# A change to a kernel

A Trainium2 kernel in Tile for eight cores. Each change is traced through the code before it is run; then its result is given, and at the end why.

## The inputs

From the reference program:

~~~python
kernel_name = 'mk_xattn_ffn_d1_seqx_r8_701e8e'
~~~

The reference program's inputs, by name, type and shape, before any split over the cores:

~~~text
x: bfloat16 [4, 256, 256]
ctx_2048: bfloat16 [4, 256, 256]
mask_BxS2_ff1: bfloat16 [4, 256]
L0_xattn_Wq: bfloat16 [256, 256]
L0_xattn_bq: bfloat16 [256]
L0_xattn_Wk: bfloat16 [256, 256]
L0_xattn_bk: bfloat16 [256]
L0_xattn_Wv: bfloat16 [256, 256]
L0_xattn_bv: bfloat16 [256]
L0_xattn_Wqf: bfloat16 [64, 16]
L0_xattn_Wkf: bfloat16 [64, 16]
L0_xattn_Wo: bfloat16 [256, 256]
L0_xattn_bo: bfloat16 [256]
L0_ffn_gate_w: bfloat16 [256, 8]
L0_ffn_w1: bfloat16 [8, 256, 1024]
L0_ffn_b1: bfloat16 [8, 1024]
L0_ffn_w2: bfloat16 [8, 1024, 256]
L0_ffn_b2: bfloat16 [8, 256]
L0_ffn_wd: bfloat16 [8, 256, 32]
L0_ffn_wu: bfloat16 [8, 32, 256]
L0_ffn_sw1: bfloat16 [256, 1024]
L0_ffn_sb1: bfloat16 [1024]
L0_ffn_sw2: bfloat16 [1024, 256]
L0_ffn_sb2: bfloat16 [256]
L0_ffn_swd: bfloat16 [256, 32]
L0_ffn_swu: bfloat16 [32, 256]
~~~

## The kernel

This version passes the check below.

~~~python
import numpy as np
import ml_dtypes
from concourse import mybir
from concourse.masks import make_identity
F32 = mybir.dt.float32
BF = mybir.dt.bfloat16
ALU = mybir.AluOpType
ACT = mybir.ActivationFunctionType
ALL = ("core_a", "core_b", "hbm")
PAIR = ("core_a", "core_b")
GROUPS = [list(range(8))]
CAP = 160
NS = 2 * CAP
NA = 128
NB = NS - NA
def input_shard_spec():
    spec = {
        "x": (PAIR, "hbm", None),
        "ctx_2048": (PAIR, None, None),
        "mask_BxS2_ff1": (PAIR, None),
    }
    for n in ("w1", "w2", "wd", "wu"):
        spec["L0_ffn_" + n] = (ALL, None, None)
    for n in ("b1", "b2"):
        spec["L0_ffn_" + n] = (ALL, None)
    return spec
def _const_b():
    p = np.arange(128)
    center = np.concatenate([np.eye(256) - 1.0 / 256, np.full((256, 1), 1.0 / 256)], axis=1)
    tri = (p[:, None] <= p[None, :]).astype(np.float64)
    slot = np.where(np.arange(NS) < CAP, np.arange(NS) + 1, CAP - 1 - np.arange(NS))
    iota = np.broadcast_to(slot[None, :], (128, NS))
    ipart = np.stack([slot[0:128], slot[128:256], np.tile(slot[256:320], 2)], axis=1)
    eps = np.zeros((128, 8, 17))
    hi = float(np.float32(1e-8).astype(ml_dtypes.bfloat16))
    eps[0, :, 16] = hi
    eps[1, :, 16] = 1e-8 - hi
    return np.concatenate([center[0:128], center[128:256], tri, iota, eps.reshape(128, 136), ipart], axis=1).astype(ml_dtypes.bfloat16)
def kernel(tc, ins, outs):
    nc = tc.nc
    W = {k.replace("L0_xattn_", "").replace("L0_ffn_", ""): v for k, v in ins.items()}
    cb_d = nc.inline_tensor(_const_b(), name="cst_b")
    with tc.sbuf_pool(name="sb", bufs=1) as sb, tc.psum_pool(name="psp", bufs=8) as pp:
        def T(shape, dt, name):
            return sb.tile(shape, dt, name=name)
        comm = dict(
            every=T([128, 8, 256], BF, "every"),
            oh=T([128, 8, 2], BF, "oh"),
            sown=T([128, 8, 1], F32, "sown"),
            yA=T([128, 8, 256], BF, "yAall"),
            yB=T([128, 8, 256], BF, "yBall"),
            yC=T([128, 9, 256], BF, "yCall"),
            ofull=T([128, 8, 256], BF, "ofull"),
        )
        ET = mybir.EngineType
        warm = T([128, 512], BF, "warm")
        nc.vector.memset(warm[:], 0.0)
        ident = T([128, 128], BF, "ident")
        eps = T([128, 1], F32, "eps")
        nc.gpsimd.memset(eps[:], 1e-5)
        scr = T([128, 2], F32, "scr")
        nc.scalar.activation(out=scr[:, 0:1], in_=eps[:], func=ACT.Sqrt)
        with (
            tc.collective(replica_groups=GROUPS, shared_outs=[v[:] for v in comm.values()], sems=12) as cc,
            tc.manual_schedule(engines={ET.PE, ET.Activation, ET.DVE, ET.Pool, ET.SP}),
        ):
            _body(tc, nc, ins, outs[0], W, cb_d, sb, pp, T, comm, cc, warm, eps, scr, ident)
def _body(tc, nc, ins, out, W, cb_d, sb, pp, T, comm, cc, warm, eps, scr, ident):
    every, oh, sown = comm["every"], comm["oh"], comm["sown"]
    yAall, yBall, yCall, ofull = comm["yA"], comm["yB"], comm["yC"], comm["ofull"]
    PE, DVE, SC, PL = nc.tensor, nc.vector, nc.scalar, nc.gpsimd
    def ps(name, dt=F32):
        return pp.tile([128, 512 if dt == F32 else 1024], dt, tag="ps", name=name)
    def bcast(sem, dst, src, **kw):
        cc.remote_dma_broadcast_einops(dst[:], src[:], remote_sem=cc.sems[sem], **kw)
        cc.wait_inc(cc.sems[sem], 16, acquire=[dst[:]])
    AG = dict(repeat="R p f -> S p R f")
    A2A = dict(rearrange="R p S f -> S p R f")
    cb = T([128, 514 + 128 + NS + 139], BF, "cb")
    ctx = T([128, 2, 256], BF, "ctx")
    x = T([128, 256], BF, "x")
    wk = T([128, 2, 256], BF, "wk")
    wq = T([128, 2, 256], BF, "wq")
    wv = T([128, 2, 256], BF, "wv")
    wo = T([128, 2, 256], BF, "wo")
    wf = T([64, 2, 16], BF, "wf")
    bk = T([128, 2], BF, "bk")
    bq = T([128, 2], BF, "bq")
    boc = T([128, 2], BF, "boc")
    msk = T([128, 2], BF, "msk")
    gw = T([128, 2, 8], BF, "gw")
    w1 = T([128, 2, 1024], BF, "w1")
    w2 = T([128, 8, 256], BF, "w2")
    b1 = T([128, 8], BF, "b1")
    b1z = T([128, 1024], BF, "b1z")
    sw1 = T([128, 2, 1024], BF, "sw1")
    sw2 = T([128, 8, 256], BF, "sw2")
    sb1 = T([128, 8], BF, "sb1")
    bvz = T([128, 256], BF, "bvz")
    wd = T([128, 2, 128], BF, "wd")
    wu = T([128, 256], BF, "wu")
    swd = T([128, 2, 128], BF, "swd")
    swu = T([128, 256], BF, "swu")
    Z = T([128, 2, 8, 128], BF, "Z")
    def two(a):
        return a.rearrange("(t p) d -> p t d", p=128)
    def col(a):
        return a.rearrange("(t p) -> p t", p=128)
    ones3 = T([128, 192], BF, "ones3")
    ones = ones3[:, 0:128]
    make_identity(nc, ident[:])
    DVE.memset(Z[:], 0.0)
    DVE.memset(bvz[:], 0.0)
    hd = T([128, NS], BF, "hd")
    hsd = T([128, 128], BF, "hsd")
    for t in (b1z, swd, wd, swu, wu):
        DVE.memset(t[:], 0.0)
    DVE.memset(ones3[:], 1.0)
    ebase = T([128, 8], F32, "ebase")
    DVE.memset(ebase[:], float(np.e))
    for o, i in (
        (ctx[:], two(ins["ctx_2048"][0, :, :])),
        (wk[:], two(W["Wk"][:, :])),
        (wf[:, 0, :], W["Wkf"][:, :]),
        (wf[:, 1, :], W["Wqf"][:, :]),
        (x[:], ins["x"][0, :, :]),
        (wv[:], two(W["Wv"][:, :])),
        (wq[:], two(W["Wq"][:, :])),
        (cb[:], cb_d[:, :]),
        (wo[:], two(W["Wo"][:, :])),
        (bvz[0:1, :], W["bv"][:].unsqueeze(0)),
        (sw1[:], two(W["sw1"][:, :])),
    ):
        nc.sync.dma_start(out=o, in_=i)
    for o, i in (
        (bk[:], col(W["bk"][:])),
        (msk[:], col(ins["mask_BxS2_ff1"][0, :])),
        (bq[:], col(W["bq"][:])),
        (boc[:], col(W["bo"][:])),
        (gw[:], two(W["gate_w"][:, :])),
    ):
        PL.dma_start(out=o, in_=i)
    msk32 = T([128, 2], F32, "msk32")
    PL.tensor_copy(out=msk32[:], in_=msk[:])
    vext = T([128, 2, 16, 17], BF, "vext")
    PL.tensor_copy(out=vext[:, :, :, 16], in_=msk[:].unsqueeze(2).to_broadcast([128, 2, 16]))
    id32 = T([128, 128], F32, "id32")
    PL.tensor_copy(out=id32[:], in_=ident[:])
    for t in (hd, hsd):
        PL.memset(t[:], 0.0)
        PL.memset(t[32:33, :], 1.0)
    for o, i in (
        (b1z[0:1, :], W["b1"][0, :].unsqueeze(0)),
        (sb1[:], col(W["sb1"][:])),
        (swd[:, :, 0:32], two(W["swd"][:, :])),
        (w1[:], two(W["w1"][0, :, :])),
        (wd[:, :, 0:32], two(W["wd"][0, :, :])),
        (b1[:], col(W["b1"][0, :])),
        (w2[:], two(W["w2"][0, :, :])),
        (wu[0:32, :], W["wu"][0, :, :]),
        (wu[32:33, :], W["b2"][0, :].unsqueeze(0)),
        (sw2[:], two(W["sw2"][:, :])),
        (swu[0:32, :], W["swu"][:, :]),
        (swu[32:33, :], W["sb2"][:].unsqueeze(0)),
    ):
        nc.sync.dma_start(out=o, in_=i)
    def fill(n, cols=512):
        wm = ps("warm_ps")
        for _ in range(n):
            PE.matmul(wm[:, 0:cols], lhsT=warm[:, 0:128], rhs=warm[:, 0:cols], start=True, stop=True)
    fill(4)
    cen = [cb[:, 0:257], cb[:, 257:514]]
    tri = cb[:, 514:642]
    iota = cb[:, 642:642 + NS]
    epsr = cb[:, 642 + NS:778 + NS]
    ipart = cb[:, 778 + NS:781 + NS]
    def tpose4(w, name):
        t = ps("tp_" + name, BF)
        for a in range(2):
            for b in range(2):
                PE.transpose(t[:, b * 256 + a * 128:b * 256 + a * 128 + 128], w[:, a, b * 128:(b + 1) * 128], ident[:])
        o = T([128, 2, 256], BF, "T_" + name)
        DVE.tensor_copy(out=o[:], in_=t[:, 0:512].rearrange("p (a b) -> p a b", a=2))
        return o
    def tpose2(src, name):
        t = ps("tp_" + name, BF)
        for i in range(2):
            PE.transpose(t[:, i * 128:(i + 1) * 128], src[:, i * 128:(i + 1) * 128], ident[:])
        o = T([128, 2, 128], BF, "T_" + name)
        DVE.tensor_copy(out=o[:], in_=t[:, 0:256].rearrange("p (a b) -> p a b", a=2))
        return o
    def stats(src, name):
        st = T([128, 6], F32, name + "_st")
        DVE.bn_stats(out=st[:], in_=src)
        mv = T([128, 2], F32, name + "_mv")
        DVE.bn_aggr(out=mv[:], in_=st[:])
        sd = T([128, 1], F32, name + "_sd")
        SC.activation(out=sd[:], in_=mv[:, 1:2], func=ACT.Sqrt, bias=eps[:])
        rs = T([128, 1], F32, name + "_rs")
        return mv, sd, rs
    def zfill(k, cp):
        zf = Z[0:64, k].rearrange("p a b -> p (a b)")
        diag = zf[:, 0:1008].rearrange("p (a b) -> p a b", b=144)[:, :, 0:16]
        cp(out=diag, in_=wf[:, k, :].unsqueeze(1).to_broadcast([64, 7, 16]))
        cp(out=Z[0:64, k, 7, 112:128], in_=wf[:, k, :])
    def bd_mm(k):
        t = ps("bd_ps", BF)
        for h in range(8):
            PE.matmul(t[:, h * 64:(h + 1) * 64], lhsT=Z[:, k, h, :], rhs=ident[:, 0:64], is_transpose=True, start=True, stop=True)
        return t
    def relu(o, i, eng):
        if eng is SC:
            SC.activation(out=o, in_=i, func=ACT.Relu)
        else:
            DVE.tensor_scalar(out=o, in0=i, scalar1=0.0, scalar2=None, op0=ALU.max)
    def bias(o, i, b, eng):
        if eng is SC:
            SC.activation(out=o, in_=i, func=ACT.Identity, bias=b)
        else:
            DVE.tensor_scalar(out=o, in0=i, scalar1=b, scalar2=None, op0=ALU.add)
    def tp(w, name):
        t = ps("tp_" + name, BF)
        for a in range(2):
            for b in range(2):
                PE.transpose(t[:, b * 256 + a * 128:b * 256 + a * 128 + 128], w[:, a, b * 128:(b + 1) * 128], ident[:])
        return t
    def tpe(t, name):
        o = T([128, 2, 256], BF, "T_" + name)
        DVE.tensor_copy(out=o[:], in_=t[:, 0:512].rearrange("p (a b) -> p a b", a=2))
        return o
    zfill(0, SC.copy)
    tp_ctx = tp(ctx, "ctx")
    ctxT = tpe(tp_ctx, "ctx")
    tp_wk = tp(wk, "wk")
    wkT = tpe(tp_wk, "wk")
    zfill(1, SC.copy)
    bd0_ps = bd_mm(0)
    bdk = T([128, 512], BF, "bd0")
    SC.copy(out=bdk[:], in_=bd0_ps[:, 0:512])
    mv1 = T([128, 2], F32, "ln1_mv")
    st1 = T([128, 6], F32, "ln1_st")
    DVE.bn_stats(out=st1[:], in_=x[:])
    DVE.bn_aggr(out=mv1[:], in_=st1[:])
    kT = T([128, 2, 256], BF, "kT")
    for o in range(2):
        t = ps("kt")
        for i in range(2):
            PE.matmul(t[:, 0:256], lhsT=wkT[:, i, o * 128:(o + 1) * 128], rhs=ctxT[:, i, :], start=i == 0, stop=i == 1)
        bias(kT[:, o, :], t[:, 0:256], bk[:, o:o + 1], DVE if o else SC)
    sd1 = T([128, 1], F32, "ln1_sd")
    rs1 = T([128, 1], F32, "ln1_rs")
    SC.activation(out=sd1[:], in_=mv1[:, 1:2], func=ACT.Sqrt, bias=eps[:])
    bd1_ps = bd_mm(1)
    tp_wv = tp(wv, "wv")
    DVE.reciprocal(out=rs1[:], in_=sd1[:])
    xn = T([128, 256], BF, "xn")
    DVE.tensor_scalar(out=xn[:], in0=x[:], scalar1=mv1[:, 0:1], scalar2=rs1[:], op0=ALU.subtract, op1=ALU.mult)
    wvT = tpe(tp_wv, "wv")
    kp = T([128, 2, 1024], BF, "kp")
    def keyfeat(n, g, eng):
        t = ps("kp_ps")
        PE.matmul(t[:, 0:512], lhsT=kT[:, g, n * 128:(n + 1) * 128], rhs=bdk[:], start=True, stop=True)
        relu(kp[:, n, g * 512:(g + 1) * 512], t[:, 0:512], eng)
    keyfeat(0, 0, SC)
    keyfeat(1, 0, DVE)
    keyfeat(0, 1, SC)
    keyfeat(1, 1, SC)
    tp_xn = ps("tp_xn", BF)
    for i in range(2):
        PE.transpose(tp_xn[:, i * 128:(i + 1) * 128], xn[:, i * 128:(i + 1) * 128], ident[:])
    tp_wq = tp(wq, "wq")
    xnT = T([128, 2, 128], BF, "T_xn")
    DVE.tensor_copy(out=xnT[:], in_=tp_xn[:, 0:256].rearrange("p (a b) -> p a b", a=2))
    wqT = tpe(tp_wq, "wq")
    for n in range(2):
        t = ps("v_ps")
        o = t[:, 0:256]
        PE.matmul(o, lhsT=ones, rhs=bvz[:], start=True, stop=False)
        for i in range(2):
            PE.matmul(o, lhsT=ctxT[:, i, n * 128:(n + 1) * 128], rhs=wvT[:, i, :], start=False, stop=i == 1)
        vo, vi = vext[:, n, :, 0:16], o.rearrange("p (a b) -> p a b", a=16)
        if n:
            DVE.tensor_scalar(out=vo, in0=vi, scalar1=msk[:, n:n + 1], scalar2=None, op0=ALU.mult)
        else:
            SC.activation(out=vo, in_=vi, func=ACT.Copy, scale=msk32[:, n:n + 1])
    bdq = T([128, 512], BF, "bd1")
    DVE.tensor_copy(out=bdq[:], in_=bd1_ps[:, 0:512])
    qT = T([128, 2, 128], BF, "qT")
    for o in range(2):
        t = ps("qt")
        for i in range(2):
            PE.matmul(t[:, 0:128], lhsT=wqT[:, i, o * 128:(o + 1) * 128], rhs=xnT[:, i, :], start=i == 0, stop=i == 1)
        bias(qT[:, o, :], t[:, 0:128], bq[:, o:o + 1], SC)
    qp = T([128, 8, 128], BF, "qp")
    def queryfeat(g, eng):
        t = ps("qp_ps")
        for j in range(4):
            PE.matmul(t[:, j * 128:(j + 1) * 128], lhsT=bdq[:, j * 128:(j + 1) * 128], rhs=qT[:, g, :], start=True, stop=True)
        relu(qp[:, g * 4:(g + 1) * 4, :], t[:, 0:512].rearrange("p (a b) -> p a b", a=4), eng)
    kv = [ps("kv0"), ps("kv1")]
    kvhi = T([128, 2, 136], BF, "kvhi")
    kvlo = T([128, 2, 136], BF, "kvlo")
    for b in range(2):
        for j in range(4):
            p = b * 4 + j
            for n in range(2):
                PE.matmul(kv[b][:, j * 34:(j + 1) * 34], lhsT=kp[:, n, p * 128:(p + 1) * 128], rhs=vext[:, n, 2 * p:2 * p + 2, :].rearrange("p a b -> p (a b)"), start=n == 0, stop=n == 1)
    for b in range(2):
        DVE.tensor_copy(out=kvhi[:, b, :], in_=kv[b][:, 0:136])
    queryfeat(0, SC)
    queryfeat(1, DVE)
    for b in range(2):
        DVE.tensor_tensor(out=kvlo[:, b, :], in0=kv[b][:, 0:136], in1=kvhi[:, b, :], op=ALU.subtract)
    t = ps("tp_xT", BF)
    for i in range(2):
        PE.transpose(t[:, i * 128:(i + 1) * 128], x[:, i * 128:(i + 1) * 128], ident[:])
    xT = T([128, 2, 128], BF, "T_xT")
    SC.copy(out=xT[:], in_=t[:, 0:256].rearrange("p (a b) -> p a b", a=2))
    gwc_ps = ps("gwc_ps")
    for i in range(2):
        for o in range(2):
            PE.matmul(gwc_ps[:, i * 8:(i + 1) * 8], lhsT=cen[o][:, i * 128:(i + 1) * 128], rhs=gw[:, o, :], start=o == 0, stop=o == 1)
    gwhl = T([128, 2, 16], BF, "gwhl")
    gwv = gwc_ps[:, 0:16].rearrange("p (a b) -> p a b", a=2)
    woT = T([128, 2, 257], BF, "woTc")
    for g in range(2):
        t = ps("wo_ps")
        for o in range(2):
            PE.matmul(t[:, 0:257], lhsT=wo[:, o, g * 128:(g + 1) * 128], rhs=cen[o], start=o == 0, stop=o == 1)
        SC.copy(out=woT[:, g, :], in_=t[:, 0:257])
    DVE.tensor_copy(out=gwhl[:, :, 0:8], in_=gwv)
    DVE.tensor_tensor(out=gwhl[:, :, 8:16], in0=gwv, in1=gwhl[:, :, 0:8], op=ALU.subtract)
    nm = [ps("num_ps0"), ps("num_ps1")]
    for t in nm:
        PE.matmul(t[:, 0:136], lhsT=ones, rhs=epsr, start=True, stop=False)
    for kvx in (kvhi, kvlo):
        for b in range(2):
            for j in range(4):
                for hh in range(2):
                    p = b * 4 + j
                    rows = slice(64 * hh, 64 * hh + 64)
                    PE.matmul(nm[hh][:, p * 17:p * 17 + 17], lhsT=qp[rows, p, :], rhs=kvx[rows, b, j * 34 + hh * 17:j * 34 + hh * 17 + 17], start=False, stop=p == 7 and kvx is kvlo)
    g2_ps = ps("g2_ps")
    for i in range(2):
        for k in range(2):
            for o in range(2):
                PE.matmul(g2_ps[:, i * 8:(i + 1) * 8], lhsT=wo[:, o, i * 128:(i + 1) * 128], rhs=gwhl[:, o, k * 8:(k + 1) * 8], start=k + o == 0, stop=k + o == 2)
    g2 = T([128, 16], F32, "g2")
    SC.copy(out=g2[:], in_=g2_ps[:, 0:16])
    lg_ps = ps("lg_ps")
    x1_ps = ps("x1_ps")
    for i in range(2):
        PE.matmul(x1_ps[:, 0:257], lhsT=xT[:, i, :], rhs=cen[i], start=i == 0, stop=False)
        PE.matmul(x1_ps[:, 0:257], lhsT=boc[:, i:i + 1].to_broadcast([128, 128]), rhs=cen[i], start=False, stop=False)
    def lg_early():
        for i in range(2):
            for k in range(2):
                PE.matmul(lg_ps[:, 0:8], lhsT=xT[:, i, :], rhs=gwhl[:, i, k * 8:(k + 1) * 8], start=i + k == 0, stop=False)
                PE.matmul(lg_ps[:, 0:8], lhsT=boc[:, i:i + 1].to_broadcast([128, 128]), rhs=gwhl[:, i, k * 8:(k + 1) * 8], start=False, stop=False)
    rden = T([128, 2, 8], F32, "rden")
    attn = T([128, 256], F32, "attn")
    attnv = attn[:].rearrange("p (j h c) -> p j h c", h=2, c=16)
    attnT = T([128, 2, 128], BF, "attnT")
    attnT32 = T([128, 2, 128], F32, "attnT32")
    for hh in range(2):
        nv = nm[hh][:, 0:136].rearrange("p (h c) -> p h c", c=17)
        DVE.reciprocal(out=rden[:, hh, :], in_=nv[:, :, 16])
    for hh in range(2):
        nv = nm[hh][:, 0:136].rearrange("p (h c) -> p h c", c=17)
        DVE.tensor_tensor(out=attnv[:, :, hh, :], in0=nv[:, :, 0:16], in1=rden[:, hh, :].unsqueeze(2).to_broadcast([128, 8, 16]), op=ALU.mult)
    at = []
    for g in range(2):
        t = ps("at_ps")
        PE.transpose(t[:, 0:128], attn[:, g * 128:(g + 1) * 128], id32[:])
        at.append(t)
    SC.copy(out=attnT[:, 0, :], in_=at[0][:, 0:128])
    DVE.tensor_copy(out=attnT[:, 1, :], in_=at[1][:, 0:128])
    lg_early()
    for g in range(2):
        PE.matmul(x1_ps[:, 0:257], lhsT=attnT[:, g, :], rhs=woT[:, g, :], start=False, stop=g == 1)
    DVE.tensor_copy(out=attnT32[:, 0, :], in_=at[0][:, 0:128])
    SC.copy(out=attnT32[:, 1, :], in_=at[1][:, 0:128])
    for i in range(2):
        PE.matmul(lg_ps[:, 0:8], lhsT=attnT32[:, i, :], rhs=g2[:, i * 8:(i + 1) * 8], start=False, stop=i == 1)
    sq = T([128, 256], BF, "sq")
    ssq = T([128, 1], F32, "ssq")
    SC.activation(out=sq[:], in_=x1_ps[:, 0:256], func=ACT.Square, accum_out=ssq[:])
    sd2 = T([128, 1], F32, "sd2")
    SC.activation(out=sd2[:], in_=ssq[:], func=ACT.Sqrt, bias=eps[:], scale=1.0 / 256)
    rs2 = T([128, 1], F32, "rs2")
    mx = T([128, 8], F32, "mx")
    mcol = T([128, 1], F32, "mcol")
    DVE.tensor_copy(out=mcol[:], in_=x1_ps[:, 256:257])
    DVE.max(out=mx[:], in_=lg_ps[:, 0:8])
    pay = T([128, 8, 2], BF, "pay")
    xn2 = T([128, 256], BF, "xn2")
    DVE.reciprocal(out=rs2[:], in_=sd2[:])
    DVE.tensor_tensor(out=pay[:], in0=lg_ps[:, 0:8].unsqueeze(2).to_broadcast([128, 8, 2]), in1=mx[:, 0:2].unsqueeze(1).to_broadcast([128, 8, 2]), op=ALU.is_equal)
    bcast(0, oh, pay, **A2A)
    SC.activation(out=xn2[:], in_=x1_ps[:, 0:256], func=ACT.Copy, scale=rs2[:])
    x1 = T([128, 256], F32, "x1")
    SC.activation(out=x1[:], in_=x1_ps[:, 0:256], func=ACT.Identity, bias=mcol[:])
    for f in range(2):
        cols = slice(f * 128, f * 128 + 128)
        cc.remote_dma_broadcast_einops(every[:, :, cols], xn2[:, cols], remote_sem=cc.sems[1 + 6 * f], **AG)
        cc.wait_inc(cc.sems[1 + 6 * f], 16, acquire=[every[:, :, cols]])
    SC.activation(out=scr[:, 1:2], in_=sd2[:], func=ACT.Gelu)
    dl = T([128, 8], F32, "dl")
    DVE.tensor_scalar(out=dl[:], in0=lg_ps[:, 0:8], scalar1=mx[:, 0:1], scalar2=rs2[:], op0=ALU.subtract, op1=ALU.mult)
    ex = T([128, 8], F32, "ex")
    PL.tensor_tensor(out=ex[:], in0=ebase[:], in1=dl[:], op=ALU.pow)
    GR = [(0, NA, 4), (NA, NB, 2)]
    hps = {}
    def prefill(gi, q):
        o, n, grp = GR[gi]
        t = hps[gi, q] = ps("h_ps")
        for j in range(grp):
            i = q * grp + j
            PE.matmul(t[:, j * n:(j + 1) * n], lhsT=b1z[:, i * 128:(i + 1) * 128], rhs=ones3[:, 0:n], start=j == 0, stop=False)
    prefill(0, 0)
    prefill(0, 1)
    fill(1)
    xn2T = tpose2(xn2, "xn2")
    fill(1)
    hs = T([128, 8, 128], BF, "hs")
    hs_ps = {}
    def up_mm(q, js):
        if q not in hs_ps:
            hs_ps[q] = ps("hs_ps")
        for j in js:
            i = q * 4 + j
            for c in range(2):
                PE.matmul(hs_ps[q][:, j * 128:(j + 1) * 128], lhsT=sw1[:, c, i * 128:(i + 1) * 128], rhs=xn2T[:, c, :], start=c == 0, stop=c == 1)
    def up_act(q):
        for j in range(4):
            i = q * 4 + j
            SC.activation(out=hs[:, i, :], in_=hs_ps[q][:, j * 128:(j + 1) * 128], func=ACT.Gelu, bias=sb1[:, i:i + 1])
    cum_ps = ps("cum_ps")
    ohf = oh[:].rearrange("p r k -> p (r k)")
    PE.matmul(cum_ps[:, 0:16], lhsT=tri, rhs=ohf, start=True, stop=False)
    for d in range(1, 8):
        PE.matmul(cum_ps[:, 2 * d:16], lhsT=ones, rhs=ohf[:, 0:16 - 2 * d], start=False, stop=d == 7)
    cumv = cum_ps[:, 0:16].rearrange("p (r k) -> p r k", k=2)
    wc = T([128, 8, 2], F32, "wcum")
    DVE.tensor_tensor(out=wc[:], in0=cumv, in1=oh[:], op=ALU.mult)
    s2 = T([128, 8, 1], F32, "s2")
    DVE.tensor_tensor(out=s2[:, :, 0], in0=wc[:, :, 0], in1=wc[:, :, 1], op=ALU.subtract)
    bcast(2, sown, s2, **A2A)
    up_mm(0, range(4))
    up_act(0)
    up_mm(1, range(4))
    up_act(1)
    PM = T([128, 8, NS], BF, "PM")
    xd = T([128, 2, NS], BF, "xd")
    sx = T([128, 1], F32, "sx")
    rsx = T([128, 1], F32, "rsx")
    sp = T([128, 2, 8], BF, "sp")
    for r in range(8):
        DVE.tensor_scalar(out=PM[:, r, :], in0=iota, scalar1=s2[:, r, :], scalar2=None, op0=ALU.is_equal)
        if r == 3:
            DVE.reduce_sum(out=sx[:], in_=ex[:], axis=mybir.AxisListType.X)
        if r == 4:
            DVE.reciprocal(out=rsx[:], in_=sx[:])
        if r == 5:
            DVE.tensor_scalar(out=sp[:, 1, :], in0=ex[:], scalar1=rsx[:], scalar2=None, op0=ALU.mult)
    DVE.tensor_copy(out=sp[:, 0, :], in_=sown[:, :, 0])
    xd_ps = [ps("xd_ps0"), ps("xd_ps1")]
    def dispatch(f, rs):
        for r in rs:
            PE.matmul(xd_ps[f][:, 0:NS], lhsT=every[:, r, f * 128:(f + 1) * 128], rhs=PM[:, r, :], start=r == 0, stop=r == 7)
    hsd_ps = ps("hsd_ps")
    for c in range(2):
        PE.matmul(hsd_ps[:, 0:128], lhsT=swd[:, c, :], rhs=xn2T[:, c, :], start=c == 0, stop=c == 1)
    SC.activation(out=hsd[0:32, :], in_=hsd_ps[0:32, 0:128], func=ACT.Gelu)
    dispatch(0, range(4))
    dispatch(1, range(2))
    dispatch(0, range(4, 6))
    dispatch(1, range(2, 3))
    dispatch(0, range(6, 8))
    dispatch(1, range(3, 4))
    sp_ps = ps("sp_ps", BF)
    spT = T([16, 128], BF, "spT")
    PE.transpose(sp_ps[0:16, 0:128], sp[:].rearrange("p k e -> p (k e)"), ident[:])
    dispatch(1, range(4, 8))
    spb = T([128, 2, 8, 128], BF, "spb")
    SC.copy(out=xd[:, 0, :], in_=xd_ps[0][:, 0:NS])
    SC.copy(out=spT[:], in_=sp_ps[0:16, 0:128])
    sp_d = nc.dram_tensor("sp_scratch", [16, 128], BF)
    nc.sync.dma_start(out=sp_d[:, :], in_=spT[:])
    nc.sync.dma_start(out=spb[:].rearrange("p k e t -> p (k e t)"), in_=sp_d[:, :].rearrange("k t -> (k t)").unsqueeze(0).to_broadcast([128, 2048]))
    DVE.tensor_copy(out=xd[:, 1, :], in_=xd_ps[1][:, 0:NS])
    base = T([128, 256], F32, "base")
    def shared_down():
        sh_ps = ps("sh_ps")
        for i in range(8):
            PE.matmul(sh_ps[:, 0:256], lhsT=hs[:, i, :], rhs=sw2[:, i, :], start=i == 0, stop=False)
        PE.matmul(sh_ps[:, 0:256], lhsT=hsd[:], rhs=swu[:], start=False, stop=True)
        DVE.scalar_tensor_tensor(out=base[:], in0=sh_ps[:, 0:256], scalar=0.2, in1=x1[:], op0=ALU.mult, op1=ALU.add)
    PT = []
    for k in range(3):
        d = T([128, 8 if k < 2 else 4, 128], BF, "PT%d" % k)
        PT.append(d)
    spbv = spb[:].rearrange("p k (e two) t -> p k two e t", two=2)
    def retmat(k):
        if k < 2:
            DVE.scalar_tensor_tensor(out=PT[k][:], in0=spb[:, 0], scalar=ipart[:, k:k + 1], in1=spb[:, 1], op0=ALU.is_equal, op1=ALU.mult)
            return
        for w in range(2):
            h = slice(64 * w, 64 * w + 64)
            DVE.scalar_tensor_tensor(out=PT[k][h], in0=spbv[h, 0, w], scalar=ipart[h, k:k + 1], in1=spbv[h, 1, w], op0=ALU.is_equal, op1=ALU.mult)
    hsb = [T([128, 8, NA], BF, "hA"), T([128, 8, NB], BF, "hB")]
    def up_half(gi, q, c):
        o, n, grp = GR[gi]
        for j in range(grp):
            i = q * grp + j
            PE.matmul(hps[gi, q][:, j * n:(j + 1) * n], lhsT=w1[:, c, i * 128:(i + 1) * 128], rhs=xd[:, c, o:o + n], start=False, stop=j == grp - 1 and c == 1)
        if c:
            SC.activation(out=hsb[gi][:, q * grp:(q + 1) * grp, :], in_=hps[gi, q][:, 0:grp * n].rearrange("p (a b) -> p a b", a=grp), func=ACT.Gelu)
    def up(gi, q):
        o, n, grp = GR[gi]
        t = ps("h_ps")
        for j in range(grp):
            i = q * grp + j
            for c in range(2):
                PE.matmul(t[:, j * n:(j + 1) * n], lhsT=w1[:, c, i * 128:(i + 1) * 128], rhs=xd[:, c, o:o + n], start=c == 0, stop=c == 1)
        for j in range(grp):
            i = q * grp + j
            SC.activation(out=hsb[gi][:, i, :], in_=t[:, j * n:(j + 1) * n], func=ACT.Gelu, bias=b1[:, i:i + 1])
    def down(name):
        gi = int(name != "A")
        so = 64 if name == "C" else 0
        lo = 64 if name == "C" else 0
        t = ps("y_ps")
        PE.matmul(t[:, 0:256], lhsT=hd[:, GR[gi][0] + so:GR[gi][0] + so + 128], rhs=wu[:], start=True, stop=False)
        for i in range(8):
            PE.matmul(t[:, 0:256], lhsT=hsb[gi][:, i, so:so + 128], rhs=w2[:, i, :], start=False, stop=i == 7)
        y = T([128, 256], BF, "y" + name)
        (DVE.tensor_copy if name == "A" else SC.copy)(out=y[lo:128, :], in_=t[lo:128, 0:256])
        ys[name] = y[lo:128, :]
    ys = {}
    def send():
        for arm in tc.SwitchCoreId([mybir.EngineType.Pool], n=128):
            odd = arm.logical % 2
            for k, (dst, whole, src) in enumerate((
                (yAall[:], yAall[:], ys["A"]),
                (yBall[:], yBall[:], ys["B"]),
                (yCall[64 * odd:64 * odd + 64, 1 - odd:9 - odd, :], yCall[:], ys["C"]),
            )):
                cc.remote_dma_broadcast_einops(dst, src, remote_sem=cc.sems[3 + k], **AG)
                cc.wait_inc(cc.sems[3 + k], 16, acquire=[whole])
    for c in range(2):
        for q in range(2):
            up_half(0, q, c)
    hd_ps = ps("hd_ps")
    for c in range(2):
        PE.matmul(hd_ps[:, 0:NS], lhsT=wd[:, c, :], rhs=xd[:, c, :], start=c == 0, stop=c == 1)
    SC.activation(out=hd[0:32, :], in_=hd_ps[0:32, 0:NS], func=ACT.Gelu)
    for q in range(4):
        up(1, q)
    down("A")
    retmat(0)
    retmat(1)
    retmat(2)
    down("B")
    down("C")
    shared_down()
    send()
    c_ps = [ps("c_ps0"), ps("c_ps1")]
    fin = T([128, 256], BF, "fin")
    for k, src in enumerate((yAall[:], yBall[:], yCall[:, 1:9:2, :])):
        for f in range(2):
            cols = slice(f * 128, f * 128 + 128)
            for e in range(4 if k == 2 else 8):
                PE.matmul(c_ps[f][:, 0:128], lhsT=PT[k][:, e, :], rhs=src[:, e, cols], start=k + e == 0, stop=k == 2 and e == 3)
            if k == 2:
                DVE.tensor_tensor(out=fin[:, cols], in0=c_ps[f][:, 0:128], in1=base[:, cols], op=ALU.add)
    ov = out[:, :, :].flatten().rearrange("(r p f) -> p r f", r=8, p=128)
    lo = 0
    for f, n in enumerate((16, 32, 40, 40)):
        rows = slice(lo, lo + n)
        lo += n
        cc.remote_dma_broadcast_einops(ofull[rows], fin[rows], remote_sem=cc.sems[8 + f], **AG)
        cc.wait_inc(cc.sems[8 + f], 16, acquire=[ofull[rows]])
        nc.sync.dma_start(out=ov[rows], in_=ofull[rows])
~~~

## The check

Each version is built for the chip and then run in the instruction-level simulator with its race detector on. The run must end, and the outputs must be finite and agree with the reference within bounds. A version can fail by a data race, a semaphore race, a deadlock, NaN or inf, wrong values, a read of memory that it has not written, or a refusal by the build. The simulator fills memory that was never written with NaN and refuses most reads of bytes that still belong to an earlier tile. Tile gives a tile its slot at its first write; tiles of one tag take their slots in the order in which the code first writes them, while other ready work may be reordered; a deadlock over slots is found when the kernel is built.

## Change 1, to the kernel above

~~~diff
--- before.py
+++ after.py
@@ -106,6 +106,10 @@
         return a.rearrange("(t p) d -> p t d", p=128)
     def col(a):
         return a.rearrange("(t p) -> p t", p=128)
+    def pcol(t, w):
+        return t[:].rearrange("(j w c) t -> w j c t", w=2, c=16)[w]
+    def psrc(a, w):
+        return a[:].rearrange("(w t j c) -> w j c t", w=2, t=2, j=4)[w]
     ones3 = T([128, 192], BF, "ones3")
     ones = ones3[:, 0:128]
     make_identity(nc, ident[:])
@@ -133,9 +137,11 @@
     ):
         nc.sync.dma_start(out=o, in_=i)
     for o, i in (
-        (bk[:], col(W["bk"][:])),
+        (pcol(bk, 0), psrc(W["bk"], 0)),
+        (pcol(bk, 1), psrc(W["bk"], 1)),
         (msk[:], col(ins["mask_BxS2_ff1"][0, :])),
-        (bq[:], col(W["bq"][:])),
+        (pcol(bq, 0), psrc(W["bq"], 0)),
+        (pcol(bq, 1), psrc(W["bq"], 1)),
         (boc[:], col(W["bo"][:])),
         (gw[:], two(W["gate_w"][:, :])),
     ):
@@ -174,14 +180,6 @@
     iota = cb[:, 642:642 + NS]
     epsr = cb[:, 642 + NS:778 + NS]
     ipart = cb[:, 778 + NS:781 + NS]
-    def tpose4(w, name):
-        t = ps("tp_" + name, BF)
-        for a in range(2):
-            for b in range(2):
-                PE.transpose(t[:, b * 256 + a * 128:b * 256 + a * 128 + 128], w[:, a, b * 128:(b + 1) * 128], ident[:])
-        o = T([128, 2, 256], BF, "T_" + name)
-        DVE.tensor_copy(out=o[:], in_=t[:, 0:512].rearrange("p (a b) -> p a b", a=2))
-        return o
     def tpose2(src, name):
         t = ps("tp_" + name, BF)
         for i in range(2):
@@ -218,18 +216,20 @@
             SC.activation(out=o, in_=i, func=ACT.Identity, bias=b)
         else:
             DVE.tensor_scalar(out=o, in0=i, scalar1=b, scalar2=None, op0=ALU.add)
-    def tp(w, name):
+    def tp(w, name, heads=True):
         t = ps("tp_" + name, BF)
         for a in range(2):
             for b in range(2):
-                PE.transpose(t[:, b * 256 + a * 128:b * 256 + a * 128 + 128], w[:, a, b * 128:(b + 1) * 128], ident[:])
+                o = t[:, b * 256:(b + 1) * 256]
+                o = o.rearrange("p (j w c) -> p w j c", w=2, c=16)[:, a] if heads else o[:, a * 128:(a + 1) * 128]
+                PE.transpose(o, w[:, a, b * 128:(b + 1) * 128], ident[:])
         return t
     def tpe(t, name):
         o = T([128, 2, 256], BF, "T_" + name)
         DVE.tensor_copy(out=o[:], in_=t[:, 0:512].rearrange("p (a b) -> p a b", a=2))
         return o
     zfill(0, SC.copy)
-    tp_ctx = tp(ctx, "ctx")
+    tp_ctx = tp(ctx, "ctx", False)
     ctxT = tpe(tp_ctx, "ctx")
     tp_wk = tp(wk, "wk")
     wkT = tpe(tp_wk, "wk")
@@ -275,7 +275,7 @@
     for n in range(2):
         t = ps("v_ps")
         o = t[:, 0:256]
-        PE.matmul(o, lhsT=ones, rhs=bvz[:], start=True, stop=False)
+        PE.matmul(o, lhsT=ones, rhs=bvz[:].rearrange("p (w j c) -> p j w c", w=2, c=16), start=True, stop=False)
         for i in range(2):
             PE.matmul(o, lhsT=ctxT[:, i, n * 128:(n + 1) * 128], rhs=wvT[:, i, :], start=False, stop=i == 1)
         vo, vi = vext[:, n, :, 0:16], o.rearrange("p (a b) -> p a b", a=16)
@@ -292,11 +292,11 @@
             PE.matmul(t[:, 0:128], lhsT=wqT[:, i, o * 128:(o + 1) * 128], rhs=xnT[:, i, :], start=i == 0, stop=i == 1)
         bias(qT[:, o, :], t[:, 0:128], bq[:, o:o + 1], SC)
     qp = T([128, 8, 128], BF, "qp")
-    def queryfeat(g, eng):
+    def queryfeat(g):
         t = ps("qp_ps")
         for j in range(4):
             PE.matmul(t[:, j * 128:(j + 1) * 128], lhsT=bdq[:, j * 128:(j + 1) * 128], rhs=qT[:, g, :], start=True, stop=True)
-        relu(qp[:, g * 4:(g + 1) * 4, :], t[:, 0:512].rearrange("p (a b) -> p a b", a=4), eng)
+        return t[:].rearrange("p (a b) -> p a b", a=4)
     kv = [ps("kv0"), ps("kv1")]
     kvhi = T([128, 2, 136], BF, "kvhi")
     kvlo = T([128, 2, 136], BF, "kvlo")
@@ -307,15 +307,17 @@
                 PE.matmul(kv[b][:, j * 34:(j + 1) * 34], lhsT=kp[:, n, p * 128:(p + 1) * 128], rhs=vext[:, n, 2 * p:2 * p + 2, :].rearrange("p a b -> p (a b)"), start=n == 0, stop=n == 1)
     for b in range(2):
         DVE.tensor_copy(out=kvhi[:, b, :], in_=kv[b][:, 0:136])
-    queryfeat(0, SC)
-    queryfeat(1, DVE)
     for b in range(2):
         DVE.tensor_tensor(out=kvlo[:, b, :], in0=kv[b][:, 0:136], in1=kvhi[:, b, :], op=ALU.subtract)
+    qp0, qp1 = queryfeat(0), queryfeat(1)
+    relu(qp[:, 0:4, :], qp0, SC)
+    relu(qp[:, 4:6, :], qp1[:, 0:2, :], DVE)
+    relu(qp[:, 6:8, :], qp1[:, 2:4, :], SC)
     t = ps("tp_xT", BF)
     for i in range(2):
         PE.transpose(t[:, i * 128:(i + 1) * 128], x[:, i * 128:(i + 1) * 128], ident[:])
     xT = T([128, 2, 128], BF, "T_xT")
-    SC.copy(out=xT[:], in_=t[:, 0:256].rearrange("p (a b) -> p a b", a=2))
+    DVE.tensor_copy(out=xT[:], in_=t[:, 0:256].rearrange("p (a b) -> p a b", a=2))
     gwc_ps = ps("gwc_ps")
     for i in range(2):
         for o in range(2):
@@ -359,7 +361,7 @@
                 PE.matmul(lg_ps[:, 0:8], lhsT=boc[:, i:i + 1].to_broadcast([128, 128]), rhs=gwhl[:, i, k * 8:(k + 1) * 8], start=False, stop=False)
     rden = T([128, 2, 8], F32, "rden")
     attn = T([128, 256], F32, "attn")
-    attnv = attn[:].rearrange("p (j h c) -> p j h c", h=2, c=16)
+    attnv = attn[:].rearrange("p (h j c) -> p h j c", h=2, c=16)
     attnT = T([128, 2, 128], BF, "attnT")
     attnT32 = T([128, 2, 128], F32, "attnT32")
     for hh in range(2):
@@ -367,7 +369,7 @@
         DVE.reciprocal(out=rden[:, hh, :], in_=nv[:, :, 16])
     for hh in range(2):
         nv = nm[hh][:, 0:136].rearrange("p (h c) -> p h c", c=17)
-        DVE.tensor_tensor(out=attnv[:, :, hh, :], in0=nv[:, :, 0:16], in1=rden[:, hh, :].unsqueeze(2).to_broadcast([128, 8, 16]), op=ALU.mult)
+        DVE.tensor_tensor(out=attnv[:, hh], in0=nv[:, :, 0:16], in1=rden[:, hh, :].unsqueeze(2).to_broadcast([128, 8, 16]), op=ALU.mult)
     at = []
     for g in range(2):
         t = ps("at_ps")
@@ -375,11 +377,11 @@
         at.append(t)
     SC.copy(out=attnT[:, 0, :], in_=at[0][:, 0:128])
     DVE.tensor_copy(out=attnT[:, 1, :], in_=at[1][:, 0:128])
+    SC.copy(out=attnT32[:, 0, :], in_=at[0][:, 0:128])
+    DVE.tensor_copy(out=attnT32[:, 1, :], in_=at[1][:, 0:128])
     lg_early()
     for g in range(2):
         PE.matmul(x1_ps[:, 0:257], lhsT=attnT[:, g, :], rhs=woT[:, g, :], start=False, stop=g == 1)
-    DVE.tensor_copy(out=attnT32[:, 0, :], in_=at[0][:, 0:128])
-    SC.copy(out=attnT32[:, 1, :], in_=at[1][:, 0:128])
     for i in range(2):
         PE.matmul(lg_ps[:, 0:8], lhsT=attnT32[:, i, :], rhs=g2[:, i * 8:(i + 1) * 8], start=False, stop=i == 1)
     sq = T([128, 256], BF, "sq")
~~~

### Trace

Step 1. Hunks in order.
- `pcol` and `psrc` are new views that split the partition axis of a `[128, 2]` tile and a 256-long DRAM vector.
- The `bk` and `bq` loads become two Pool-queue DMAs each, with those views.
- `tpose4`, which has no caller, goes.
- `tp` gains `heads=True`; the transpose output becomes a stepped view of one bank. `ctx` passes `False`.
- The `v_ps` bias matmul takes a 4-D `rhs` view of `bvz`.
- `queryfeat` returns its PSUM view. Three `relu` calls follow the `kvlo` subtractions, two of them on `qp1`.
- The `xT` copy moves from ScalarE to VectorE.
- `attnv` becomes `(h j c)` and its write index changes.
- The `attnT32` copies move before `lg_early()` and swap engines.

Step 2. Is the head permutation consistent? In `tp`, source row `a*128 + j*16 + c` goes to column `j*32 + a*16 + c`. For a=0, j=0 that is column 0. For a=0, j=3 it is 96. For a=1, j=7 it is 240. So new head `2j+a` holds old head `8a+j`. Wk, Wq and Wv all use the default, so `kT`, `qT` and `vext` share the order. `ctx` keeps the plain order because its rows are sequence positions. The view `(w j c) -> p j w c` of `bvz` emits element `w*128+j*16+c` at position `j*32+w*16+c`, the same map. `nm[hh]` column p holds new head 2p+hh, which is old head 8hh+p, and `attnv[:, hh]` puts it at `hh*128 + p*16`. Old order is restored before `wo`, `g2` and `woT`, none of which is permuted. The arithmetic agrees.

Step 3. Is the stepped transpose output legal in PSUM? The tile is BF. The Trainium skill's PSUM page says that 2-byte transposes write aligned pairs, and land correctly with unit step and even innermost runs on 4-byte boundaries. Runs here have 16 elements and start at multiples of 32 bytes. The second transpose (a=1) fills the gaps of the first, and nothing accumulates, so clearing the bits loses no data. `tpe` reads columns 0:512, all covered: four transposes of 128. Whether the builder insists on equal ranks between a `[128, 8, 16]` output and a 128-column input, or between the 4-D `rhs` and the 2-D `o`, is not printed; the element counts match (128 and 256).

Step 4. Can two engines meet in one bank at `qp1`? `relu(qp[:, 4:6, :], qp1[:, 0:2, :], DVE)` and `relu(qp[:, 6:8, :], qp1[:, 2:4, :], SC)` read one bank from two engines. That collides on the chip if unordered, but Tile serializes any same-bank pair of two engines within a tensor. The `at` copies now keep each bank on one engine: SC on `at[0]`, DVE on `at[1]`. No conflict.

Step 5. Do the moved reads close a slot cycle? First writes on PE remain kv0, kv1, qp0, qp1, tp_xT, gwc_ps, wo_ps, so order under the tag is unchanged. VectorE now runs kvhi, kvhi, kvlo, kvlo, half a relu, the xT copy, then `gwhl`. Every input is produced by PE instructions ahead of those outputs' consumers. kv0 and kv1 are released by kvlo, which needs only kv and kvhi. ScalarE runs relu qp0, relu of half qp1, then the `woT` copies. `lg_early()` reads `xT`, `gwhl` and `boc`, all earlier, and the early `attnT32` copies need only `at`. There is no cycle.

Step 6. Does `psrc` name the right bias? New column `m = t*128 + j*32 + w*16 + c`, with j in 0..3, stands for old index `w*128 + (4t+j)*16 + c = w*128 + t*64 + j*16 + c`. That is `(w t j c)`. Example: w=1, t=1, j=3, c=15 gives source 255 and target partition 127, column 1. The intent is right, and the two sides have equal shape `[4, 16, 2]`.

Step 7. Can the DMA reach the partitions that `pcol` names? The line is `t[:].rearrange("(j w c) t -> w j c t", w=2, c=16)[w]`. Dim 0 is j with a step of 32 rows and count 4. Dim 1 is c with a step of one row and count 16. Dim 2 is t with step 1 and count 2. j and c do not merge, since 16 rows of c cover only half of the 32-row step. So a non-leading dim steps whole partitions. The Trainium skill's DMA page states exactly this case: such an SBUF-side pattern builds and runs, but the DGE takes the partition from dim 0 only and applies later steps within that partition's row. The exemption is for a destination walked through a DGE shape register, and nothing printed asks for one.

Step 8. Follow the bytes for w=0. A row of `bk` is 2 elements, 4 bytes. At j=0, c=0 the pair lands at partition 0, columns 0 and 1. At c=1 it lands 2 elements further along partition 0, beyond the tile's row. At c=15 it is 60 bytes on. At j=1 the same happens from partition 32, and at j=3 from partition 96. For w=1 the starts are partitions 16, 48, 80 and 112. So 8 partitions of `bk` receive values, and 120 are never written. `bq` fares the same.

Step 9. Who reads them first? `bias(kT[:, o, :], t[:, 0:256], bk[:, o:o + 1], DVE if o else SC)` takes all 128 partitions; the first trip is o=0 on ScalarE. No memset covers `bk` or `bq`, and the old `col` loads are gone. So the read meets never-written bytes, besides the DMA's own run past the tile's row. If the simulator instead treats the pattern as flat indexing, every partition is filled (w=0 gives 0-15, 32-47, 64-79, 96-111; w=1 the rest) and the values are right.

Step 10. Weighing. The permutation, PSUM use, slot order and engine moves hold. The one fault that follows from a stated rule is the split-partition destination of the `bk` and `bq` DMAs, which is certain on every schedule under that rule. Its first sign is the access outside the tile and then the read of unfilled bias partitions; NaN in `kT` would be its consequence. The remaining doubt is whether the simulator keeps to the chip's addressing or to flat indexing. The forecast is a failure by unwritten or out-of-bounds memory, with a pass not far behind.

Verdict before the run: it reads memory that it has not written, or goes out of bounds (chance of passing: 45 in 100).

### Result

The version read memory that it had not written, or went out of bounds.

~~~text
concourse.bass_interp.WorkerFailure: Worker process crashed during simulation: 1 (exit code 1), 2 (exit code 1), 3 (exit code 1), 4 (exit code 1), 5 (exit code 1), 6 (exit code 1), 7 (exit code 1), 8 (exit code 1)
Worker 1 raised ValueError: bk_127: access pattern [[64, 4], [1, 32], [1, 1]] at element offset 0, with 2-byte elements, spans bytes [0, 64) of each partition, counted from the tensor's first byte there, but the tensor's bytes there are [0, 4). On trn2 a run past the end does not wrap into the next partition: it lands on whatever is allocated after the tensor in the same one. Keep the access inside the tensor, or allocate one tensor that covers the whole range
(The other workers' errors are in this exception's `raised`, and on stderr.)
~~~

## Trying a fix

Steps 7 and 8 found it: in `bk_127`, `[64, 4]` is j, stepping 32 rows of 2 elements; `[1, 32]` is c merged with t, bytes [0, 64) against a row's [0, 4). `bq` shares it. Each (w, j) block of 16 partitions needs its own DMA.

~~~diff
--- before.py
+++ after.py
@@ -107,8 +107,8 @@
     def col(a):
         return a.rearrange("(t p) -> p t", p=128)
-    def pcol(t, w):
-        return t[:].rearrange("(j w c) t -> w j c t", w=2, c=16)[w]
-    def psrc(a, w):
-        return a[:].rearrange("(w t j c) -> w j c t", w=2, t=2, j=4)[w]
+    def pcol(t, w, j):
+        return t[j * 32 + w * 16:j * 32 + w * 16 + 16, :]
+    def psrc(a, w, j):
+        return a[:].rearrange("(w t j c) -> w j c t", w=2, t=2, j=4)[w, j]
     ones3 = T([128, 192], BF, "ones3")
     ones = ones3[:, 0:128]
@@ -138,9 +138,7 @@
         nc.sync.dma_start(out=o, in_=i)
     for o, i in (
-        (pcol(bk, 0), psrc(W["bk"], 0)),
-        (pcol(bk, 1), psrc(W["bk"], 1)),
+        *[(pcol(bk, w, j), psrc(W["bk"], w, j)) for w in range(2) for j in range(4)],
         (msk[:], col(ins["mask_BxS2_ff1"][0, :])),
-        (pcol(bq, 0), psrc(W["bq"], 0)),
-        (pcol(bq, 1), psrc(W["bq"], 1)),
+        *[(pcol(bq, w, j), psrc(W["bq"], w, j)) for w in range(2) for j in range(4)],
         (boc[:], col(W["bo"][:])),
         (gw[:], two(W["gate_w"][:, :])),
~~~

Each destination is now 16 adjacent partitions by 2 columns, so dim 0 alone carries the partitions; eight blocks fill all 128 of `bk`, and eight fill `bq`. The source keeps the map of step 6. The Pool queue carries 19 loads in this loop instead of 7, and a bias read waits for eight. The first fault may have hidden a complaint about the ranks of the transpose output or of the `bvz` operand. A pass remains the likelier outcome. Chance of passing: 82 in 100.

The patched version passed the check.

The pass confirms that sixteen-partition destinations are accepted and give values within bounds; the patched version was not run on a chip. The patch cures the fault, adds no order between engines, and keeps the whole head permutation. Its cost is count: 19 loads in the Pool loop instead of 7. `bq` is mended alongside `bk`, though no run tested either alone. The complaint about ranks that the forecast feared did not come.

## Why change 1 failed

The Trainium skill's DMA page has the rule that decides the case: on the SBUF side the partition comes from dim 0 alone, and every later dim moves within one partition's row. Before the change, `bk[:]` and `bq[:]` were whole-tile destinations, with all rearranging left to `col` on the DRAM side. The fault is real on a chip too: that page records, measured on trn2, that such a DMA builds, runs and puts data in unrelated SBUF bytes.

The trace in hindsight. The forecast was right in kind, though it gave a pass 45 in 100. Step 7 decided it, and step 8 followed the bytes. The result settles the doubt of steps 9 and 10: the simulator refuses the pattern and does not use flat indexing. It stops at the access itself, so the unwritten read of `bk` in step 9 and the NaN in step 10 were not reached. Step 3 left open the ranks of the stepped transpose output and of the 4-D `rhs`. The patched version keeps both and passes, so the check accepts both forms.

To carry over. When a DMA's SBUF side is rearranged across partitions, write out its [step, count] list: only the leading dim may step partitions, and every later dim must stay inside one partition's row. The exception is a destination walked through a DGE shape register, which may step partitions in later dims.
